# A change to a kernel

A Trainium2 kernel in raw Bass. Each change is traced through the code before it is run; then its result is given, and at the end why.

## The inputs

From the reference program:

~~~python
kernel_name = 'mk_sandwich_d4_jaxref_r8_53e42c'
~~~

The reference program's inputs, by name, type and shape:

~~~text
L0_attn_x: float32 [2, 1024, 512]
L0_attn_Wq: float32 [512, 16, 32]
L0_attn_bq: float32 [16, 32]
L0_attn_Wk: float32 [512, 16, 1]
L0_attn_bk: float32 [16, 1]
L0_attn_Wv: float32 [512, 16, 1]
L0_attn_bv: float32 [16, 1]
L0_ffn_gate_w: float32 [1792, 512]
L0_ffn_gate_su: float32 [1792, 4]
L0_ffn_gate_sv: float32 [4, 512]
L0_ffn_up_w: float32 [1792, 512]
L0_ffn_up_su: float32 [1792, 4]
L0_ffn_up_sv: float32 [4, 512]
L0_ffn_down_w: float32 [512, 1792]
L0_ffn_down_su: float32 [512, 4]
L0_ffn_down_sv: float32 [4, 1792]
L1_attn_Wqkv: float32 [512, 544]
L1_attn_Wo: float32 [512, 512]
L1_ffn_sign: float32 [512, 512]
L1_ffn_scale: float32 []
L2_attn_in_proj_w: float32 [10304, 512]
L2_attn_conv_weight: float32 [6144, 4]
L2_attn_conv_bias: float32 [6144]
L2_attn_dt_bias: float32 [64]
L2_attn_A_log: float32 [64]
L2_attn_D: float32 [64]
L2_attn_norm_weight: float32 [4096]
L2_attn_out_proj_w: float32 [512, 4096]
L2_ffn_scaling0: float32 [512]
L2_ffn_scaling2: float32 [512]
L2_ffn_scaling4: float32 [512]
L2_ffn_bias: float32 [512]
L2_ffn_w1_bits: int32 [512, 512]
L2_ffn_w3_bits: int32 [512, 512]
L3_attn_Wqkv: float32 [512, 384]
L3_attn_bqkv: float32 [384]
L3_attn_Wo: float32 [128, 512]
L3_attn_bo: float32 [512]
L3_ffn_gate_qweight: int32 [64, 1376]
L3_ffn_gate_scales: float16 [4, 1376]
L3_ffn_gate_zeros: int32 [4, 172]
L3_ffn_up_qweight: int32 [64, 1376]
L3_ffn_up_scales: float16 [4, 1376]
L3_ffn_up_zeros: int32 [4, 172]
L3_ffn_down_qweight: int32 [172, 512]
L3_ffn_down_scales: float16 [11, 512]
L3_ffn_down_zeros: int32 [11, 64]
~~~

## The kernel

This version passes the check below. Parts that the changes do not touch are left out, as marked.

~~~python
from contextlib import ExitStack, contextmanager
import numpy as np
import concourse.bass as bass
from concourse import mybir
F32 = mybir.dt.float32
F16 = mybir.dt.float16
I32 = mybir.dt.int32
ALU = mybir.AluOpType
ACT = mybir.ActivationFunctionType
AXX = mybir.AxisListType.X
ds = bass.ds
P = 128
TOK = 2048
NT = TOK // P
NB = 2
TPB = NT // NB
NG = 4
GT = NT // NG
GW = GT * P
C = 512
KT = C // P
EPS = 1e-5
WS = 64.0
ACTS = 64.0
H0, D0 = 32, 16
F0 = 1792 // P
RANK = 4
class Tally:
    def __init__(self, base=0):
        self.base, self.off = base, 0
# ... lines 31 to 34 left out
class Chain(Tally):
    def __init__(self, eng, sem):
        super().__init__()
        self.eng, self.sem = eng, sem
    def mark(self, ins):
        ins.then_inc(self.sem, 1)
        self.add()
        return self()
# ... lines 43 to 52 left out
        for (t, per), (base, off) in zip(tallies, outside):
# ... lines 54 to 57 left out
    for (t, per), (base, off) in zip(tallies, outside):
        t.base, t.off = base, off + n * per
def build(nc, A, start=0, stop=8):
    yb = 1 if start == 0 else 0
    ctx = ExitStack()
    with ctx:
        def sb(name, shape, dt):
            return ctx.enter_context(nc.sbuf_tensor(name, shape, dt))
        def sem(name):
            return ctx.enter_context(nc.semaphore(name))
# ... lines 68 to 79 left out
        def carve(at, shape, dt):
            n = int(np.prod(shape))
            words = n if dt in (F32, I32) else n // 2
            v = arena[:, at // 4:at // 4 + words]
            if dt is not F32:
                v = v.bitcast(dt)
            if len(shape) > 1:
                names = "abcd"[:len(shape)]
                v = v.rearrange(f"p ({' '.join(names)}) -> p {' '.join(names)}",
                                **{k: s for k, s in zip(names[1:], shape[1:])})
            return v
# ... lines 91 to 96 left out
        y_ready = sem("y_ready")
# ... lines 98 to 100 left out
        y_norm = sem("y_norm")
# ... lines 102 to 115 left out
        class Tail:
            @staticmethod
            def dve_y_stats(dve, ch, r, j, y):
                dve.wait_ge(y_ready, r + 1)
# ... lines 120 to 134 left out
            def act_y_norm(act, r, j, y):
                q = j % 2
                act.wait_ge(y_rs, r + 1)
                nc.scalar.activation(tmp[:, q, :], y, ACT.Identity, bias=rs[:, 0, q, 1:2],
                                     scale=rs[:, 0, q, 0:1]).then_inc(y_norm, 1)
            @staticmethod
            def dve_add(dve, r, t, j):
                dve.wait_ge(y_norm, r + 1)
# ... lines 143 to 163 left out
            def act_x_norm(act, n, t, j):
                q = j % 2
                act.wait_ge(x_rs, n + 1)
                nc.scalar.activation(xn[:, q, :], x[:, t, :], ACT.Identity, bias=rs[:, 1, q, 1:2],
                                     scale=rs[:, 1, q, 0:1]).then_inc(x_norm, 1)
# ... lines 169 to 185 left out
            def act_hi(act, n, t):
                act.wait_ge(x_tr, n + 1)
                nc.scalar.activation(xt_hi[:, :, ds(t * P, P)], ps_t[:, :, :], ACT.Copy).then_inc(xt_h, 1)
            @staticmethod
            def dve_lo(dve, n, t):
                dve.wait_ge(xt_h, n + 1)
                nc.vector.tensor_tensor(xt_lo[:, :, ds(t * P, P)], ps_t[:, :, :], xt_hi[:, :, ds(t * P, P)],
                                        ALU.subtract).then_inc(xt_ok, 1)
        def y_psum(j):
            return ps_y[:, j % 2, :]
        def dve_group(dve, ch, s, g, y=y_psum, last_layer=False, before=None, tiles=GT):
# ... lines 197 to 256 left out
        def pe_group(pe, s, g, y_tile, last_layer=False, late=2, tiles=GT):
# ... lines 258 to 292 left out
        FW = F0 * P
        gh = carve(0, [KT, FW], F16)
        gl = carve(14336, [KT, FW], F16)
        uh = carve(2 * 14336, [KT, FW], F16)
        ul = carve(3 * 14336, [KT, FW], F16)
        dh = carve(4 * 14336, [F0, C], F16)
        dl = carve(5 * 14336, [F0, C], F16)
# ... lines 300 to 312 left out
        def steps0():
# ... lines 314 to 326 left out
            for g in range(NG):
# ... lines 328 to 333 left out
                for q, part in enumerate(parts):
# ... lines 335 to 348 left out
        for m, (h_, l_) in enumerate(((gh, gl), (uh, ul))):
            for k in range(KT):
                for c in range(4):
                    chunks.append((m, k, slice(c * QW, (c + 1) * QW), h_[:, k, c * QW:(c + 1) * QW],
                                   l_[:, k, c * QW:(c + 1) * QW]))
        for f in range(F0):
            chunks.append((2, f, slice(0, C), dh[:, f, :], dl[:, f, :]))
# ... lines 356 to 364 left out
        w1_lo = sem("w1_lo")
        gate_ready = sem("gate_ready")
        up_ready = sem("up_ready")
        silu_ok = sem("silu_ok")
# ... lines 369 to 375 stand in the diff
                cols = ds(g * GW, GW)
                for f in range(F):
                    i = g * F + (base + f)
# ... lines 379 to 384 stand in the diff
                                     xt_lo[:, k, cols], k == 0, k == KT - 1)
                    last.then_inc(gate_ready, 1)
                    for k in range(KT):
                        last = three(pe, ps_g[:, b + 1, :], uh[:, k, fc], ul[:, k, fc], xt_hi[:, k, cols],
                                     xt_lo[:, k, cols], k == 0, k == KT - 1)
                    last.then_inc(up_ready, 1)
                if n_down and isinstance(g, int):
                    pe.wait_ge(w_ok, n_down)
                def y_tile(j):
                    r = g * GT + (NT * (s - yb) + j)
                    if j >= 2:
                        pe.wait_ge(y_norm, r - 1)
                    tok = slice(j * P, (j + 1) * P)
                    for f in range(F):
                        if j == 0:
                            pe.wait_ge(hid_lo, g * F + (base + f + 1))
                        last = three(pe, ps_y[:, j % 2, :], hh[:, f, tok], hl[:, f, tok], dh[:, f, :], dl[:, f, :],
                                     f == 0, f == F - 1)
                    last.then_inc(done or y_ready, 1)
                pe_group(pe, s, g, y_tile, last_layer, late=1)
            if n_down:
                group(0)
                with pe.Fori(0, NG - 1) as i:
                    group(i + 1)
            else:
                with pe.Fori(0, NG) as g:
                    group(g)
        def act_ffn(act, s, F, hh, base, eps, sg, hd, y=y_psum, last_layer=False, before=None, beside=None):
            def group(g):
                for f in range(F):
                    i = g * F + (base + f)
# ... lines 416 to 419 left out
                    nc.scalar.activation(sg[:, f % 2, :], ps_g[:, b, :], ACT.Silu, scale=1.0 / WS).then_inc(silu_ok, 1)
                    if f:
                        act.wait_ge(hid_ok, i)
                        nc.scalar.activation(hh[:, f - 1, :], hd[:, (f - 1) % 2, :], ACT.Copy).then_inc(hid_hi, 1)
                    if beside and isinstance(g, int):
                        beside(f)
                act.wait_ge(hid_ok, g * F + (base + F))
                nc.scalar.activation(hh[:, F - 1, :], hd[:, (F - 1) % 2, :], ACT.Copy).then_inc(hid_hi, 1)
                if last_layer:
                    act_group(act, s, g, eps, y, True, before(g) if before else None)
                else:
                    act_group_apart(act, s, g, eps, y, lambda j: None)
            if beside:
# ... lines 433 to 438 left out
        def dve_ffn(dve, ch, s, F, hh, hl, base, sg, hd, y=y_psum, last_layer=False, beside=None):
            def group(g):
                for f in range(F):
# ... lines 442 to 449 left out
                    if f:
                        dve.wait_ge(hid_hi, i)
                        nc.vector.tensor_tensor(hl[:, f - 1, :], hd[:, (f - 1) % 2, :], hh[:, f - 1, :],
                                                ALU.subtract).then_inc(hid_lo, 1)
                    if beside and isinstance(g, int):
                        beside(f)
                dve.wait_ge(hid_hi, g * F + (base + F))
                nc.vector.tensor_tensor(hl[:, F - 1, :], hd[:, (F - 1) % 2, :], hh[:, F - 1, :],
                                        ALU.subtract).then_inc(hid_lo, 1)
# ... lines 459 to 567 left out
        def tails2():
            at, s = {}, 0
# ... lines 570 to 575 left out
        def steps2():
            steps, r, rows = [], 0, 0
# ... lines 578 to 713 left out
        s5_raw = carve(64080, [2, KT, C], I32)
# ... lines 715 to 734 left out
        INTER = 1376
        F3 = -(-INTER // P)
        FW3 = F3 * P
        A7 = 0
        g7h = carve(A7, [KT, FW3], F16)
        g7l = carve(A7 + 11264, [KT, FW3], F16)
        u7h = carve(A7 + 2 * 11264, [KT, FW3], F16)
        u7l = carve(A7 + 3 * 11264, [KT, FW3], F16)
        d7h = carve(A7 + 4 * 11264, [F3, C], F16)
        d7l = carve(A7 + 5 * 11264, [F3, C], F16)
        hid7h = carve(67584, [F3, GW], F16)
        hid7l = carve(67584 + 11264, [F3, GW], F16)
# ... lines 747 to 769 stand in the diff
        a6_ql = carve(8192, [2, TOK], F16)
        a6_vh = carve(16384, [NT, D3], F16)
        a6_vl = carve(20480, [NT, D3], F16)
        a6_p = carve(24576, [2, S6], F32)
# ... lines 774 to 780 left out
        a6_bo = carve(49168, [C], F32)
        a6_qk = carve(51216, [3, GW], F32)
        a6_ph = carve(57360, [TPB, P], F16)
        a6_pl = carve(59408, [TPB, P], F16)
# ... lines 785 to 791 stand in the diff
        a6_pp = sem("a6_pp")
        a6_pf = sem("a6_pf")
        a6_pho = sem("a6_pho")
        a6_s = sem("a6_s")
# ... lines 796 to 798 left out
        a6_tho = sem("a6_tho")
        a6_tlo = sem("a6_tlo")
        a6_o = sem("a6_o")
        a6_oho = sem("a6_oho")
# ... lines 803 to 809 stand in the diff
        SC6 = float(np.float32(1.0) / np.sqrt(np.float32(D3)))
        def arena_free(eng, layer):
            if layer > start:
                if layer == 1:
                    eng.wait_ge(xt_ok, 2 * NT)
                else:
                    eng.wait_ge(y_ready, NT * (layer - start - yb))
        def on(layer):
            return start <= layer < stop
        def sp_x(sp):
            xin = A["L0_attn_x"].rearrange("b (t p) c -> p (b t) c", p=P)
            for q in range(4):
                sp.dma_start(x[:, q * 4:(q + 1) * 4, :], xin[:, q * 4:(q + 1) * 4, :]).then_inc(x_in[q], 16)
                if q == 0 and on(0):
# ... lines 824 to 826 left out
        def sp_l0_attn(sp):
# ... lines 828 to 830 left out
            row = lambda n, w: A[n].rearrange("a b -> (a b)").rearrange("(o n) -> o n", o=1).broadcast_to([P, w])
# ... lines 832 to 834 left out
        def sp_l0_ffn(sp):
            names = [("gate_wT", "gate_suT", "gate_sv"), ("up_wT", "up_suT", "up_sv"), ("down_wT", "down_svT", "down_su")]
            for i, (m, k, cols, _, _) in enumerate(chunks):
# ... lines 838 to 851 left out
        def sp_out(sp):
            xout = A["out"].rearrange("b (t p) c -> p (b t) c", p=P)
            for q in range(4):
                if stop > 1:
                    sp.wait_ge(x_new, (stop - start - yb - 1) * NT + (q + 1) * 4)
# ... lines 857 to 866 left out
        def pool_l0_ffn(pool):
            for i in range(len(chunks) + 1):
# ... lines 869 to 876 left out
                if i:
                    m, k, cols, h_, l_ = chunks[i - 1]
                    w = cols.stop - cols.start
                    pool.wait_ge(w1_hi, i)
                    nc.gpsimd.tensor_tensor(l_, we1[:, (i - 1) % 2, 0:w], h_, ALU.subtract).then_inc(w1_lo, 1)
        def pe_front(pe):
            pe.wait_ge(consts_ok, 5)
            for what, n in STEPS0:
# ... lines 885 to 892 left out
                elif what == "qkv":
                    if n == 0:
                        pe.wait_ge(a0_wh, 2)
                    pe.wait_ge(xt_ok, SEQ0.index(("x0", n * GT + GT - 1)) + 1)
# ... lines 897 to 907 left out
        def rank(pe, i):
            m, k, cols, _, _ = chunks[i]
# ... lines 910 to 922 left out
        def act_front(act):
            act.wait_ge(consts_ok, 5)
            for what, n in STEPS0:
# ... lines 926 to 930 left out
                elif what == "hi":
                    kind, i = SEQ0[n]
                    act.wait_ge(x_tr, n + 1)
                    nc.scalar.activation(xt_hi[:, :, ds(i * P, P)], psum[:, 6 + n % 2, :].rearrange("p (k c) -> p k c", k=KT),
                                         ACT.Copy).then_inc(xt_h, 1)
                elif what == "qkv" and n == 0:
                    act.wait_ge(a0_w, 2)
                    nc.scalar.activation(w0h, w0, ACT.Copy, scale=WS).then_inc(a0_wh, 1)
                elif what == "logits":
                    act.wait_ge(a0_lg, n + 2)
                    nc.scalar.activation(lg0, lg0, ACT.Exp, scale=float(D0) ** -0.5).then_inc(a0_ex, 1)
# ... lines 942 to 944 left out
                elif what == "chunk":
                    if n < len(chunks):
# ... lines 947 to 950 left out
                        nc.scalar.activation(rank1[:, n % 2, 0:w], ps_y[:, n % 2, 0:w], ACT.Copy,
                                             scale=WS).then_inc(w1_rk, 1)
                    if n:
                        m, k, cols, h_, l_ = chunks[n - 1]
                        w = cols.stop - cols.start
                        act.wait_ge(w1_eff, n)
                        nc.scalar.activation(h_, we1[:, (n - 1) % 2, 0:w], ACT.Copy).then_inc(w1_hi, 1)
        def act_l0_ffn(act):
            act_ffn(act, 1 - start, F0, hid_h, 0, epsc[:, 1:2], sg1, hd1)
        def dve_front(dve, ch):
            for what, n in STEPS0:
# ... lines 962 to 971 left out
                elif what == "lo":
                    kind, i = SEQ0[n]
                    dve.wait_ge(xt_h, n + 1)
                    nc.vector.tensor_tensor(xt_lo[:, :, ds(i * P, P)], psum[:, 6 + n % 2, :].rearrange("p (k c) -> p k c", k=KT),
                                            xt_hi[:, :, ds(i * P, P)], ALU.subtract).then_inc(xt_ok, 1)
# ... lines 977 to 981 left out
                elif what == "qkv":
                    if n == 0:
                        dve.wait_ge(a0_wh, 1)
                        nc.vector.scalar_tensor_tensor(out=w0l, in0=w0, scalar=WS, in1=w0h, op0=ALU.mult,
                                                       op1=ALU.subtract).then_inc(a0_wh, 1)
# ... lines 987 to 994 left out
                elif what == "logits":
                    ch.wait(ch())
                    ch.link(nc.vector.tensor_reduce(mx0, lg0, AXX, ALU.max))
                    nc.vector.tensor_tensor(lg0, lg0, mx0.unsqueeze(3).broadcast_to([P, GT, D0, D0]),
                                            ALU.subtract).then_inc(a0_lg, 1)
# ... lines 1000 to 1028 left out
        def sp_l1_attn(sp):
# ... lines 1030 to 1039 left out
            for what, p, *u in STEPS2:
                if what == "ring":
                    piece = RING2[p]
                    if piece == ("kp", piece[1], 1):
                        sp.wait_ge(a2_md, p + 3)
                        for rep, src in enumerate((a2_kh, a2_kl, a2_kh, a2_kl)):
                            sp.dma_start(a2_ks[piece[1]][rep * D2:(rep + 1) * D2], src[0:D2]).then_inc(a2_dma, 16)
# ... lines 1047 to 1056 left out
        def q_rows(sp, r, gg):
            sp.wait_ge(a2_md, r + 3)
            for h in range(8):
                for rep, src in enumerate((a2_qh, a2_qh, a2_ql, a2_ql)):
                    sp.dma_start(a2_qs[rep * D2:(rep + 1) * D2, h:H2:8, gg * GW:(gg + 1) * GW],
                                 src[h * D2:(h + 1) * D2]).then_inc(a2_dma, 16)
# ... lines 1063 to 1191 left out
        def act_l1_attn(act):
# ... lines 1193 to 1197 left out
            for what, p, *u in STEPS2:
                if what == "ring":
                    kind, *piece = RING2[p]
                    bank = psum[:, p % 3, :]
                    if kind == "kp":
# ... lines 1203 to 1206 left out
                        nc.scalar.activation(a2_kh[0:D2, gg * GW:(gg + 1) * GW], bank[0:D2, :], ACT.Copy,
                                             scale=1.0 / WS).then_inc(a2_khi, 1)
# ... lines 1209 to 1233 left out
                elif what == "turn_hi":
                    act.wait_ge(a2_tr, p + 1)
                    nc.scalar.activation(a2_ah.rearrange("p k c -> p (k c)"), ps_m, ACT.Copy,
                                         scale=ACTS).then_inc(a2_thi, 1)
# ... lines 1238 to 1383 left out
        QI, QS = 2 * KT, 3 * KT
# ... lines 1385 to 1448 left out
        def act_piece(act, gi, j):
            act.wait_ge(m4_ri[j % 2], (gi * (QS // 2) + (j // 2 + 1)) * 16)
            q = j % QS
            if q < QI:
                v = nc.scalar.activation(m4_wh[:, q % KT, q // KT * SW:(q // KT + 1) * SW], m4_raw[:, j % 2, :], ACT.Copy,
                                         scale=WS)
            else:
                v = nc.scalar.activation(m4_wh[:, q - QI, IW:], m4_raw[:, j % 2, 0:C], ACT.Copy,
                                         scale=m4_nw[:, q - QI:q - QI + 1])
# ... lines 1458 to 1560 left out
        def before(act, gi, x, q):
# ... lines 1562 to 1804 left out
        def pool_l2_attn(pool):
# ... lines 1806 to 1808 left out
            def spread(gi, j):
                n = gi * CG + j
                heads = [a[:, ds(gi * HG + j * HS, HG)].unsqueeze(2) for a in (m4_ah, m4_al)]
                pool.wait_ge(m4_sp, n * 3 + 1)
                alone(pool)
                for q in range(2):
                    nc.gpsimd.tensor_tensor(m4_ar[:, q], heads[q].broadcast_to([P, HG, P]),
                                            m4_le.unsqueeze(1).broadcast_to([P, HG, P]), ALU.mult).then_inc(m4_ak, 1)
                pool.wait_ge(m4_sp, n * 3 + 2)
                alone(pool)
                for q in range(2):
                    nc.gpsimd.tensor_tensor(m4_ab[:, q].rearrange("p (h c) -> p h c", c=PS),
                                            heads[q].broadcast_to([P, HG, PS]),
                                            m4_on[:, 0:PS].unsqueeze(1).broadcast_to([P, HG, PS]),
                                            ALU.mult).then_inc(m4_ak, 1)
# ... lines 1824 to 1828 left out
            def slot(gi, x, c):
# ... lines 1830 to 1844 left out
                nc.gpsimd.tensor_tensor(m4_yl, sg, m4_yh, ALU.subtract).then_inc(m4_ylo, 1)
# ... lines 1846 to 2011 left out
        def out_proj(pe, gi, j, after=None):
# ... lines 2013 to 2028 left out
        def late_steps():
            first = 2 * NT
            y_slot = {(u if u < first else u + 1): u for u in range(3 * NT)}
            x_stats = {u + 2: u for u in range(first)}
            x_late = {u + 1: u for u in range(first, 3 * NT)}
            x_scale = {u + 2: u for u in range(3 * NT)}
# ... lines 2035 to 2041 stand in the diff
                a = t - first
                attend, ahead = 0 <= a < NT, 0 <= a + 1 < NT
                u, v, z = y_slot.get(t, -1), x_stats.get(t, -1), x_scale.get(t, -1)
                late, w = x_late.get(t, -1), planes.get(t, -1)
# ... lines 2046 to 2065 left out
                if t in prep:
                    add(prep[t], 0)
# ... lines 2068 to 2079 left out
                if u >= 0:
                    add("y_scale", u)
                    add("y_norm", u)
# ... lines 2083 to 2116 left out
        Y5, X5 = NT * (4 - start - yb), NT * (5 - start)
        def y_of(u):
            return (m4_acc[:, u, :] if u < NT else s5_y[:, u % 2, :] if u < 2 * NT else a6_y[u % 2])
# ... lines 2120 to 2125 left out
        def sp_late(sp):
            sp.wait_ge(m4_ok, GS * CG + 1)
            row = lambda n, a, w: A[n][a:a + w].rearrange("(o n) -> o n", o=1).broadcast_to([P, w])
# ... lines 2129 to 2131 left out
            sp.dma_start(s5_raw[:, 1], A["w3T"].rearrange("(k p) n -> p k n", p=P)).then_inc(s5_in, 16)
            sp.dma_start(s5_s4, row("L2_ffn_scaling4", 0, C)).then_inc(s5_in, 16)
            sp.dma_start(s5_b, row("L2_ffn_bias", 0, C)).then_inc(s5_in, 16)
            sp.dma_start(a6_raw, A["L3_attn_Wqkv"].rearrange("(k p) n -> p k n", p=P)).then_inc(a6_in, 16)
# ... lines 2136 to 2141 stand in the diff
            nc.gpsimd.tensor_tensor(rs[:, 1, u % 2, 0:1], sd[:, 1, u % 2:u % 2 + 1], epsc[:, 4:5],
                                    ALU.pow).then_inc(x_sd, 1)
        def pool_late(pool):
            pool.wait_ge(x_back, 32)
            for what, u, *f in STEPS5:
                q = u % 2
                r, n = u + Y5, u + X5
                if what == "stats":
                    v = f[0]
                    if u >= 0:
                        pool.wait_ge(y_norm, r - 1)
# ... lines 2153 to 2159 left out
                elif what == "add":
                    pool.wait_ge(y_norm, r + 1)
                    nc.gpsimd.tensor_tensor(x[:, u % NT, :], x[:, u % NT, :], tmp[:, q, :], ALU.add).then_inc(x_new, 1)
                elif what == "biased":
                    pool.wait_ge(s5_sm, u + 1)
                    nc.gpsimd.tensor_tensor(s5_y[:, q, :], s5_y[:, q, :], s5_b, ALU.add).then_inc(y_ready, 1)
                elif what == "k_lo" and f[0] < 2:
                    g, f = u, f[0]
                    pool.wait_ge(a6_pho, 3 * g + f + 1)
                    nc.gpsimd.tensor_tensor(a6_ql[:, f, g * GW:(g + 1) * GW], a6_qk[:, f, :],
                                            a6_qh[:, f, g * GW:(g + 1) * GW], ALU.subtract).then_inc(a6_qlo, 1)
        def act_late(act):
            for what, u, *f in STEPS5:
                q = u % 2
                r, n = u + Y5, u + X5
                if what == "y_norm":
# ... lines 2176 to 2180 left out
                elif what == "hi":
                    act.wait_ge(x_tr, n + 1)
                    nc.scalar.activation(xt_hi[:, :, (u % NT) * P:(u % NT + 1) * P],
                                         psum[:, x_bank(u), :].rearrange("p (k c) -> p k c", k=KT),
                                         ACT.Copy).then_inc(xt_h, 1)
                elif what == "rest":
                    act.wait_ge(s5_wf, KT)
                    nc.scalar.activation(s5_w1h, s5_w1, ACT.Copy).then_inc(s5_hi, 1)
                elif what == "w6":
                    act.wait_ge(a6_in, 64)
                    nc.scalar.activation(a6_wh, a6_raw, ACT.Copy, scale=WS).then_inc(a6_who, 1)
                    nc.scalar.activation(a6_oh, a6_rwo, ACT.Copy, scale=WS).then_inc(a6_who, 1)
                elif what == "h_hi":
# ... lines 2194 to 2197 left out
                    nc.scalar.activation(s5_hh[g % 2][:, f, :], psum[:, f % 2, :], ACT.Copy,
                                         scale=s5_s2[:, f:f + 1]).then_inc(s5_hhi, 1)
                elif what == "plain":
# ... lines 2201 to 2207 left out
                    nc.scalar.activation(a6_qk[:, f, :], psum[:, k_bank(g, f), :], ACT.Identity, bias=a6_b[:, f:f + 1],
                                         scale=1.0 / WS).then_inc(a6_pf, 1)
                elif what == "k_hi":
                    g, f = u, f[0]
                    if f < 2:
                        act.wait_ge(a6_pf, 3 * g + f + 1)
                        nc.scalar.activation(a6_qh[:, f, g * GW:(g + 1) * GW], a6_qk[:, f, :],
                                             ACT.Copy).then_inc(a6_pho, 1)
                    else:
                        act.wait_ge(a6_vt, g + 1)
                        nc.scalar.activation(a6_vh[:, g * GT:(g + 1) * GT, :],
                                             psum[:, k_bank(g, f), :].rearrange("p (j d) -> p j d", j=GT),
                                             ACT.Copy).then_inc(a6_pho, 1)
                elif what == "exp":
# ... lines 2222 to 2224 left out
                    nc.scalar.activation(a6_p[:, q, :], psum[:, pair(u):pair(u) + 2, :].rearrange("p a b -> p (a b)"),
                                         ACT.Exp, bias=a6_mx[:, q, 1:2], scale=SC6,
                                         accum_out=a6_mx[:, q, 2:3]).then_inc(a6_e, 1)
                elif what == "p_hi":
# ... lines 2229 to 2231 left out
                    nc.scalar.activation(a6_ph.rearrange("p a b -> p (a b)"), psum[:, 6:8, :].rearrange("p a b -> p (a b)"),
                                         ACT.Copy).then_inc(a6_tho, 1)
                elif what == "o_hi":
# ... lines 2235 to 2237 left out
                    nc.scalar.activation(a6_th, psum[:, pair(u), 0:P], ACT.Copy).then_inc(a6_oho, 1)
        def low_plane(dve, u):
            tok = slice((u % NT) * P, (u % NT + 1) * P)
            dve.wait_ge(xt_h, u + X5 + 1)
            nc.vector.tensor_tensor(xt_lo[:, :, tok], psum[:, x_bank(u), :].rearrange("p (k c) -> p k c", k=KT),
                                    xt_hi[:, :, tok], ALU.subtract).then_inc(xt_ok, 1)
        def dve_late(dve, ch):
            for what, u, *f in STEPS5:
                q = u % 2
                r, n = u + Y5, u + X5
                if what == "stats":
                    v = f[0]
                    if u >= 0:
                        if u == 0:
                            dve.wait_ge(m4_ok, GS * CG + 1)
                        if u < NT:
                            dve.sem_inc(y_ready, 1)
                        dve.wait_ge(y_ready, r + 1)
                        alone(dve)
                        y_raw = ch.mark(nc.vector.bn_stats(st6[:, 0, q, :], y_of(u)))
                    if v >= 0:
                        dve.wait_ge(x_new, v + Y5 + 1)
# ... lines 2260 to 2265 left out
                    if v >= 0:
                        ch.wait(x_raw)
                        alone(dve)
                        x_raw = ch.mark(nc.vector.bn_aggr(mv[:, 1, v % 2, :], st6[:, 1, v % 2, :]))
                    if u >= 0:
                        ch.wait(y_raw)
                        nc.vector.tensor_scalar(sd[:, 0, q:q + 1], mv[:, 0, q, 1:2], 1.0,
                                                float(EPS * WS ** 2) if u < NT else float(EPS),
# ... lines 2274 to 2278 left out
                elif what == "late_stats":
# ... lines 2280 to 2282 left out
                    x_raw = ch.mark(nc.vector.bn_stats(st6[:, 1, q, :], x[:, u % NT, :]))
# ... lines 2284 to 2300 left out
                elif what == "w1":
                    dve.wait_ge(s5_in, 96)
                    nc.vector.tensor_scalar(s5_w1, s5_raw[:, 0], 2.0, -1.0, ALU.mult, ALU.add).then_inc(s5_w, 1)
                elif what == "scale":
                    dve.wait_ge(s5_w, 1)
                    for k in range(KT):
                        nc.vector.tensor_scalar(s5_w1[:, k, :], s5_w1[:, k, :], s5_s0[:, k:k + 1], WS, ALU.mult,
                                                ALU.mult).then_inc(s5_wf, 1)
                elif what == "rest":
# ... lines 2310 to 2312 left out
                    nc.vector.tensor_tensor(s5_w1l, s5_w1, s5_w1h, ALU.subtract).then_inc(s5_w, 1)
                elif what == "w6":
                    dve.wait_ge(a6_who, 2)
                    nc.vector.scalar_tensor_tensor(out=a6_wl, in0=a6_raw, scalar=WS, in1=a6_wh, op0=ALU.mult,
# ... lines 2317 to 2322 stand in the diff
                    nc.vector.scalar_tensor_tensor(out=s5_hl[g % 2][:, f, :], in0=psum[:, f % 2, :], scalar=s5_s2[:, f:f + 1],
                                                   in1=s5_hh[g % 2][:, f, :], op0=ALU.mult,
                                                   op1=ALU.subtract).then_inc(s5_hlo, 1)
                elif what == "scaled":
                    dve.wait_ge(s5_w, 3)
                    dve.wait_ge(s5_p, u + 1)
                    if u >= 2:
                        dve.wait_ge(y_norm, u + NT + Y5 - 1)
                    nc.vector.tensor_tensor(s5_y[:, q, :], psum[:, 6 + q, :], s5_s4, ALU.mult).then_inc(s5_sm, 1)
                elif what == "k_lo" and f[0] == 2:
                    g = u
                    dve.wait_ge(a6_pho, 3 * g + 3)
                    nc.vector.tensor_tensor(a6_vl[:, g * GT:(g + 1) * GT, :],
                                            psum[:, k_bank(g, 2), :].rearrange("p (j d) -> p j d", j=GT),
                                            a6_vh[:, g * GT:(g + 1) * GT, :], ALU.subtract).then_inc(a6_vlo, 1)
                elif what == "maximum":
                    dve.wait_ge(a6_s, u + 1)
                    ch.link(nc.vector.tensor_reduce(a6_mx[:, q, 0:1],
                                                    psum[:, pair(u):pair(u) + 2, :].rearrange("p a b -> p (a b)"),
                                                    AXX, ALU.max))
                    nc.vector.tensor_scalar(a6_mx[:, q, 1:2], a6_mx[:, q, 0:1], -SC6, None, ALU.mult).then_inc(a6_m, 1)
                elif what == "p_lo":
                    dve.wait_ge(a6_tho, u + 1)
                    nc.vector.tensor_tensor(a6_pl.rearrange("p a b -> p (a b)"), psum[:, 6:8, :].rearrange("p a b -> p (a b)"),
# ... lines 2347 to 2360 stand in the diff
                    nc.vector.scalar_tensor_tensor(out=a6_y[q], in0=psum[:, pair(u) + 1, :], scalar=a6_mx[:, q, 4:5],
                                                   in1=a6_bo, op0=ALU.mult, op1=ALU.add).then_inc(y_ready, 1)
        def pe_late(pe):
            pe.wait_ge(m4_ok, GS * CG + 1)
            for what, u, *f in STEPS5:
                r, n = u + Y5, u + X5
# ... lines 2367 to 2426 left out
                elif what == "scores":
                    b, tok = u // TPB, slice(u * P, (u + 1) * P)
                    if u < 2:
                        pe.wait_ge(s5_hlo, NG * KT)
                        pe.wait_ge(a6_pf, 6)
                    else:
                        pe.wait_ge(y_ready, Y5 + 2 * NT + u - 1)
# ... lines 2434 to 2452 left out
                        last = three(pe, psum[:, pair(u), 0:P], a6_vh[:, b * TPB + k, :], a6_vl[:, b * TPB + k, :],
                                     a6_ph[:, k, :], a6_pl[:, k, :], k == 0, k == TPB - 1)
                    last.then_inc(a6_o, 1)
                elif what == "out":
# ... lines 2457 to 2516 stand in the diff
                    act.wait_ge(p7_y, g * GT + (j + 1))
                    if j >= 2:
                        act.wait_ge(y_norm, g * GT + (NT * (7 - start - yb) + j - 1))
                    nc.scalar.activation(y7[:, j % 2, :], ps_y[:, j % 2, :], ACT.Copy,
# ... lines 2521 to 2531 stand in the diff
            sp_x(sp)
            if on(1):
                sp_l0_ffn(sp)
            if on(2):
                sp_l1_attn(sp)
            if on(3):
                sp_l1_ffn(sp)
            if on(4):
                sp_l2_attn(sp)
            if on(5):
                sp_late(sp)
            if on(7):
# ... lines 2544 to 2546 left out
        def _(pool):
            ch = Chain(pool, pool_seq)
            pool_consts(pool, ch)
            if on(1):
                pool_l0_ffn(pool)
            if on(2):
                pool_l1_attn(pool)
            if on(4):
                pool_l2_attn(pool)
            if on(5):
                pool_late(pool)
        @block.tensor
        def _(pe):
            pe_front(pe)
            if on(1):
                pe_l0_ffn(pe)
            if on(2):
                pe_l1_attn(pe)
            if on(3):
                pe_l1_ffn(pe)
            if on(4):
                pe_l2_attn(pe)
            if on(5):
                pe_late(pe)
            if on(7):
                pe_l3_ffn(pe)
        @block.scalar
        def _(act):
            ch = Chain(act, act_seq)
            act_front(act)
            if on(1):
# ... lines 2578 to 2589 left out
        def _(dve):
# ... lines 2591 to 2674 left out
    A = {k: nc.dram_tensor(k, a.shape, mybir.dt.from_np(a.dtype), kind="ExternalInput").ap()
         for k, a in arrays.items()}
# ... lines 2677 to 2679 left out
~~~

## The check

Each version is built for the chip and then run in the instruction-level simulator with its race detector on. The run must end, and the outputs must be finite and agree with the reference within bounds. A version can fail by a data race, a semaphore race, a deadlock, NaN or inf, wrong values, a read of memory that it has not written, or a refusal by the build. The simulator fills memory that was never written with NaN and refuses most reads of bytes that still belong to an earlier tile.

## Change 1, to the kernel above

~~~diff
--- before.py
+++ after.py
@@ -369,7 +369,8 @@
         hid_ok = sem("hid_ok")
         hid_hi = sem("hid_hi")
         hid_lo = sem("hid_lo")
-        def pe_ffn(pe, s, F, gh, gl, uh, ul, dh, dl, hh, hl, w_ok, n_w, base, done=None, last_layer=False, n_down=None):
+        def pe_ffn(pe, s, F, gh, gl, uh, ul, dh, dl, hh, hl, w_ok, n_w, base, done=None, last_layer=False, n_down=None,
+                   n_block=None):
             pe.wait_ge(w_ok, n_w)
             def group(g):
                 pe.wait_ge(xt_ok, g * GT + (NT * s + GT))
@@ -379,6 +380,8 @@
                     b = 2 * (f % 2)
                     if f >= 2:
                         pe.wait_ge(hid_ok, i - 1)
+                    if n_block and isinstance(g, int):
+                        pe.wait_ge(w_ok, n_block(f))
                     fc = slice(f * P, (f + 1) * P)
                     for k in range(KT):
                         last = three(pe, ps_g[:, b, :], gh[:, k, fc], gl[:, k, fc], xt_hi[:, k, cols],
@@ -747,23 +750,28 @@
         sg7 = carve(90112, [2, GW], F32)
         hd7 = carve(94208, [2, GW], F32)
         y7 = carve(98304, [2, C], F16)
-        q7 = carve(100352, [2, INTER], I32)
-        w7 = carve(100352 + 11008, [INTER], F32)
-        z7p = carve(116864, [172], I32)
-        z7 = carve(116864 + 688, [172, 8], I32)
-        s7 = carve(123056, [INTER], F16)
-        sh7 = carve(125808, [1], I32)
+        BW7 = 3 * P
+        q7 = carve(100352, [2, KT * BW7], I32)
+        w7 = carve(112640, [KT * BW7], F32)
+        z7 = carve(118784, [KT * BW7], I32)
+        s7 = carve(124928, [KT * BW7], F16)
+        sh7 = sb("sh7", [P, 1], I32)[:, :]
+        zw7 = carve(117360, [172], I32)
+        zu7 = carve(118048, [172, 8], I32)
         q7_in = [sem("q7_in0"), sem("q7_in1")]
         z7_in = sem("z7_in")
-        sh7_in = sem("sh7_in")
         q7_done = sem("q7_done")
+        z7_open = sem("z7_open")
+        z7_moved = sem("z7_moved")
         w7_f = sem("w7_f")
         w7_h = sem("w7_h")
         w7_l = sem("w7_l")
         p7_y = sem("p7_y")
         mats7 = [("gate", g7h, g7l, INTER), ("up", u7h, u7l, INTER), ("down", d7h, d7l, C)]
-        pieces7 = [(m, k, 16) for m in range(2) for k in range(KT)] + \
+        blocks7 = [(c * BW7, min(BW7, INTER - c * BW7)) for c in range(-(-INTER // BW7))]
+        pieces7 = [(m, c, 16) for c in range(len(blocks7)) for m in range(2)] + \
                   [(2, k, 16 if k < F3 - 1 else (INTER - (F3 - 1) * P) // 8) for k in range(F3)]
+        NB7 = 2 * len(blocks7)
         D3 = C // 4
         S6 = TPB * P
         a6_qh = carve(0, [2, TOK], F16)
@@ -785,7 +793,7 @@
         a6_th = carve(61456, [P], F16)
         a6_tl = carve(61712, [P], F16)
         a6_mx = carve(61968, [2, 6], F32)
-        a6_y = [carve(62016, [C], F32), carve(134016, [C], F32)]
+        a6_y = [carve(62016, [C], F32), carve(32768, [C], F32)]
         a6_in = sem("a6_in")
         a6_wok = sem("a6_wok")
         a6_who = sem("a6_who")
@@ -803,7 +811,6 @@
         a6_olo = sem("a6_olo")
         a6_yp = sem("a6_yp")
         a6_inv = sem("a6_inv")
-        a6_rd = sem("a6_rd")
         a6_qlo = sem("a6_qlo")
         a6_vlo = sem("a6_vlo")
         a6_vt = sem("a6_vt")
@@ -2035,7 +2042,7 @@
             planes = {u + 3: u for u in range(first)}
             hidden = {(7, 11, 18, 22)[g] + f: (g, f) for g in range(NG) for f in range(KT)}
             project = {(24, 28, 31, 35)[g] + f: (g, f) for g in range(NG) for f in range(3)}
-            prep = {2: "w1", 3: "scale", 4: "rest", 5: "w6"}
+            prep = {2: "w1", 3: "scale", 4: "rest", 5: "w6", 15: "z7"}
             steps = []
             add = lambda *s: steps.append(s)
             for t in range(3 * NT + 4):
@@ -2136,6 +2143,7 @@
             sp.dma_start(a6_rwo, A["L3_attn_Wo"]).then_inc(a6_in, 16)
             sp.dma_start(a6_b, A["bqkv_p"]).then_inc(a6_in, 16)
             sp.dma_start(a6_bo, row("L3_attn_bo", 0, C)).then_inc(a6_in, 16)
+            sp_zeros7(sp)
         def x_power(pool, u):
             pool.wait_ge(x_norm, u + X5 - 1)
             pool.wait_ge(x_mv, u + X5 + 1)
@@ -2317,6 +2325,8 @@
                                                    op1=ALU.subtract).then_inc(a6_wok, 1)
                     nc.vector.scalar_tensor_tensor(out=a6_ol, in0=a6_rwo, scalar=WS, in1=a6_oh, op0=ALU.mult,
                                                    op1=ALU.subtract).then_inc(a6_wok, 1)
+                elif what == "z7":
+                    dve_zeros7(dve)
                 elif what == "h_lo":
                     g, f = u, f[0]
                     dve.wait_ge(s5_hhi, g * KT + f + 1)
@@ -2347,14 +2357,14 @@
                                             a6_ph.rearrange("p a b -> p (a b)"), ALU.subtract).then_inc(a6_tlo, 1)
                 elif what == "o_lo":
                     dve.wait_ge(a6_e, u + 1)
-                    nc.vector.reciprocal(a6_mx[:, q, 3:4], a6_mx[:, q, 2:3]).then_inc(a6_rd, 1)
+                    nc.vector.reciprocal(a6_mx[:, q, 3:4], a6_mx[:, q, 2:3]).then_inc(a6_inv, 1)
                     dve.wait_ge(a6_oho, u + 1)
                     nc.vector.tensor_tensor(a6_tl, psum[:, pair(u), 0:P], a6_th, ALU.subtract).then_inc(a6_olo, 1)
-                    dve.wait_ge(a6_rd, u + 1)
+                    dve.wait_ge(a6_inv, 2 * u + 1)
                     nc.vector.tensor_scalar(a6_mx[:, q, 4:5], a6_mx[:, q, 3:4], 1.0 / WS, None,
                                             ALU.mult).then_inc(a6_inv, 1)
                 elif what == "y_out":
-                    dve.wait_ge(a6_inv, u + 1)
+                    dve.wait_ge(a6_inv, 2 * u + 2)
                     dve.wait_ge(a6_yp, u + 1)
                     if u >= 2:
                         dve.wait_ge(y_norm, u + 2 * NT + Y5 - 1)
@@ -2457,60 +2467,103 @@
                     pe.wait_ge(a6_olo, u + 1)
                     last = three(pe, psum[:, pair(u) + 1, :], a6_th, a6_tl, a6_oh, a6_ol, True, True)
                     last.then_inc(a6_yp, 1)
+        zeros7 = A["out"].rearrange("b t c -> (b t c)")
+        zeros7_gu = zeros7[0:2 * KT * INTER].rearrange("(r n) -> r n", n=INTER)
+        zeros7_d = zeros7[2 * KT * INTER:2 * KT * INTER + F3 * C].rearrange("(r n) -> r n", n=C)
+        def sp_zeros7(sp):
+            sp.dma_start(zw7[0:KT], A["L3_ffn_gate_zeros"]).then_inc(z7_moved, 16)
+            sp.dma_start(zw7[KT:2 * KT], A["L3_ffn_up_zeros"]).then_inc(z7_moved, 16)
+            sp.dma_start(zw7[32:32 + F3, 0:C // 8], A["L3_ffn_down_zeros"]).then_inc(z7_moved, 16)
+            sp.dma_start(sh7, A["shifts"]).then_inc(z7_moved, 16)
+            sp.wait_ge(z7_open, 2)
+            sp.dma_start(zeros7_gu, zu7[0:2 * KT].rearrange("p a b -> p (a b)").bitcast(F32)).then_inc(z7_moved, 16)
+            sp.dma_start(zeros7_d, zu7[32:32 + F3, 0:C // 8].rearrange("p a b -> p (a b)").bitcast(F32)).then_inc(z7_moved, 16)
+        def dve_zeros7(dve):
+            dve.wait_ge(z7_moved, 64)
+            for a, b, w in ((0, 2 * KT, INTER // 8), (32, 32 + F3, C // 8)):
+                for j in range(8):
+                    v = nc.vector.tensor_scalar(zu7[a:b, 0:w, j], zw7[a:b, 0:w], 4 * j, 15, ALU.logical_shift_right,
+                                                ALU.bitwise_and)
+                v.then_inc(z7_open, 1)
+        def part7(i):
+            m, c, rows = pieces7[i]
+            _, h_, l_, _ = mats7[m]
+            n = rows * 8
+            if m < 2:
+                at, w = blocks7[c]
+                wide = lambda t: t[:, 0:KT * w].rearrange("p (k n) -> p k n", k=KT)
+                return n, wide, h_[:, :, at:at + w], l_[:, :, at:at + w]
+            return n, (lambda t: t[0:n, 0:C]), h_[0:n, c, :], l_[0:n, c, :]
         def sp_l3_ffn(sp):
-            sp.wait_ge(y_ready, NT * (6 - start - yb))
-            sp.dma_start(sh7, A["shifts"]).then_inc(sh7_in, 16)
-            for i, (m, k, rows) in enumerate(pieces7):
-                name, _, _, w = mats7[m]
+            sp.wait_ge(y_norm, Y5 + 2 * NT)
+            sp.wait_ge(z7_moved, 96)
+            for i, (m, c, rows) in enumerate(pieces7):
+                name = mats7[m][0]
                 if i >= 2:
                     sp.wait_ge(q7_done, i - 1)
                 qw = A[f"L3_ffn_{name}_qweight"]
-                for j in range(8):
-                    sp.dma_start(q7[j:rows * 8:8, i % 2, 0:w], qw[16 * k:16 * k + rows, :]).then_inc(q7_in[i % 2], 16)
+                sc = A[f"L3_ffn_{name}_scales"]
+                if m < 2:
+                    at, w = blocks7[c]
+                    src = qw.rearrange("(k r) n -> r k n", r=16)[:, :, at:at + w]
+                    for j in range(8):
+                        sp.dma_start(q7[j:P:8, i % 2, 0:KT * w].rearrange("p (k n) -> p k n", k=KT), src).then_inc(q7_in[i % 2], 16)
+                    zs = zeros7_gu[m * KT:(m + 1) * KT, at:at + w]
+                    ss = sc[:, at:at + w]
+                    wide = lambda t: t[:, 0:KT * w].rearrange("p (k n) -> p k n", k=KT)
+                    spread = lambda v: v.unsqueeze(0).broadcast_to([P, KT, w])
+                else:
+                    for j in range(8):
+                        sp.dma_start(q7[j:rows * 8:8, i % 2, 0:C], qw[16 * c:16 * c + rows, :]).then_inc(q7_in[i % 2], 16)
+                    zs = zeros7_d[c:c + 1, :]
+                    ss = sc[c:c + 1, :]
+                    wide = lambda t: t[:, 0:C]
+                    spread = lambda v: v.broadcast_to([P, C])
+                if i:
+                    sp.wait_ge(q7_done, i)
+                sp.dma_start(wide(z7.bitcast(F32)), spread(zs)).then_inc(z7_in, 16)
                 if i:
                     sp.wait_ge(w7_f, i)
-                sp.dma_start(z7p[:, 0:w // 8], A[f"L3_ffn_{name}_zeros"][k:k + 1, :].broadcast_to([P, w // 8])).then_inc(z7_in, 16)
-                sp.dma_start(s7[:, 0:w], A[f"L3_ffn_{name}_scales"][k:k + 1, :].broadcast_to([P, w])).then_inc(z7_in, 16)
+                sp.dma_start(wide(s7), spread(ss)).then_inc(z7_in, 16)
         def dve_l3_ffn(dve, ch):
             for t in (g7h, g7l, u7h, u7l):
                 nc.vector.memset(t[:, :, INTER:FW3], 0.0).then_inc(w7_l, 1)
             for t in (d7h, d7l):
                 nc.vector.memset(t[96:P, F3 - 1, :], 0.0).then_inc(w7_l, 1)
-            dve.wait_ge(sh7_in, 16)
             def piece(i):
-                m, k, rows = pieces7[i]
-                _, h_, l_, w = mats7[m]
-                n = rows * 8
-                word = q7[0:n, i % 2, 0:w]
-                dve.wait_ge(z7_in, 32 * (i + 1))
-                for j in range(8):
-                    v = nc.vector.tensor_scalar(z7[:, 0:w // 8, j], z7p[:, 0:w // 8], 4 * j, 15, ALU.logical_shift_right,
-                                                ALU.bitwise_and)
-                ch.mark(v)
+                n, view, high, low = part7(i)
+                word, w = view(q7[:, i % 2]), view(w7)
                 dve.wait_ge(q7_in[i % 2], 128 * (i // 2 + 1))
                 ch.link(nc.vector.tensor_scalar(word, word, sh7[0:n, :], 15, ALU.logical_shift_right, ALU.bitwise_and))
                 if i:
                     dve.wait_ge(w7_l, 6 + i)
-                z = z7[0:n, 0:w // 8, :].rearrange("p a b -> p (a b)")
-                nc.vector.scalar_tensor_tensor(out=w7[0:n, 0:w], in0=word, scalar=1.0, in1=z, op0=ALU.subtract,
+                dve.wait_ge(z7_in, 32 * (i + 1))
+                nc.vector.scalar_tensor_tensor(out=w, in0=word, scalar=1.0, in1=view(z7), op0=ALU.subtract,
                                                op1=ALU.subtract).then_inc(q7_done, 1)
                 dve.wait_ge(q7_done, i + 1)
-                nc.vector.scalar_tensor_tensor(out=w7[0:n, 0:w], in0=w7[0:n, 0:w], scalar=WS, in1=s7[0:n, 0:w],
-                                               op0=ALU.mult, op1=ALU.mult).then_inc(w7_f, 1)
+                nc.vector.scalar_tensor_tensor(out=w, in0=w, scalar=WS, in1=view(s7), op0=ALU.mult,
+                                               op1=ALU.mult).then_inc(w7_f, 1)
                 dve.wait_ge(w7_h, i + 1)
-                nc.vector.tensor_tensor(l_[0:n, k, 0:w], w7[0:n, 0:w], h_[0:n, k, 0:w], ALU.subtract).then_inc(w7_l, 1)
-            for i in range(2 * KT):
+                nc.vector.tensor_tensor(low, w, high, ALU.subtract).then_inc(w7_l, 1)
+            def beside(f):
+                for i in beside7(f):
+                    piece(i)
+            for i in range(2):
                 piece(i)
             dve_ffn(dve, ch, 7 - start, F3, hid7h, hid7l, F0 * NG if on(1) else 0, sg7, hd7,
-                    y=lambda j: y7[:, j % 2, :], last_layer=True, beside=lambda f: piece(2 * KT + f))
+                    y=lambda j: y7[:, j % 2, :], last_layer=True, beside=beside)
+        def beside7(f):
+            todo = {0: (2, 3), 2: (4,), 3: (5,), 5: (6,), 6: (7,)}.get(f, ())
+            return todo + {1: (8,), 4: (9,), 7: (10, 11), 8: (12, 13), 9: (14, 15), 10: (16, 17, 18)}.get(f, ())
         def act_l3_ffn(act):
             def piece(i):
-                m, k, rows = pieces7[i]
-                _, h_, l_, w = mats7[m]
-                n = rows * 8
+                n, view, high, low = part7(i)
                 act.wait_ge(w7_f, i + 1)
-                nc.scalar.activation(h_[0:n, k, 0:w], w7[0:n, 0:w], ACT.Copy).then_inc(w7_h, 1)
-            for i in range(2 * KT):
+                nc.scalar.activation(high, view(w7), ACT.Copy).then_inc(w7_h, 1)
+            def beside(f):
+                for i in beside7(f):
+                    piece(i)
+            for i in range(2):
                 piece(i)
             def to_f16(g):
                 def go(j):
@@ -2521,11 +2574,11 @@
                                          scale=1.0 / (WS * ACTS)).then_inc(y_ready, 1)
                 return go
             act_ffn(act, 7 - start, F3, hid7h, F0 * NG if on(1) else 0, epsc[:, 0:1], sg7, hd7,
-                    y=lambda j: y7[:, j % 2, :], last_layer=True, before=to_f16,
-                    beside=lambda f: piece(2 * KT + f))
+                    y=lambda j: y7[:, j % 2, :], last_layer=True, before=to_f16, beside=beside)
         def pe_l3_ffn(pe):
-            pe_ffn(pe, 7 - start, F3, g7h, g7l, u7h, u7l, d7h, d7l, hid7h, hid7l, w7_l, 6 + 2 * KT,
-                   F0 * NG if on(1) else 0, done=p7_y, last_layer=True, n_down=6 + len(pieces7))
+            pe_ffn(pe, 7 - start, F3, g7h, g7l, u7h, u7l, d7h, d7l, hid7h, hid7l, w7_l, 8,
+                   F0 * NG if on(1) else 0, done=p7_y, last_layer=True, n_down=6 + len(pieces7),
+                   n_block=lambda f: 6 + 2 * (f // 3) + 2)
         block = ctx.enter_context(nc.Block())
         @block.sync
         def _(sp):
~~~

### Trace

1. Hunks in diff order.
 - `pe_ffn`: new argument `n_block`, and a wait on `w_ok` per `f` in an integer group.
 - Carves: `q7` [2,1536] I32, `w7` [1536] F32, `z7` [1536] I32, `s7` [1536] F16, `sh7` as its own tensor, `zw7`, `zu7`; semaphores `z7_open` and `z7_moved` added, `sh7_in` removed; `blocks7`, `pieces7`, `NB7`.
 - `a6_y[1]` moves from 134016 to 32768; `a6_rd` is removed.
 - `prep` gains step 15, "z7"; `sp_late` calls `sp_zeros7`; `dve_late` handles "z7".
 - `o_lo`/`y_out` count on `a6_inv` twice per `u`.
 - New `sp_zeros7`, `dve_zeros7`, `part7`; the `out` DRAM tensor serves as scratch for the zeros.
 - `sp_l3_ffn`, DVE and ACT `piece`, new `beside7`, and `pe_l3_ffn` with thresholds 8 and `n_block`.

2. Shapes. `BW7` = 384, INTER = 1376, so `blocks7` = (0,384), (384,384), (768,384), (1152,224). `pieces7` has indices 0..7 = (gate c0), (up c0), (gate c1), (up c1), (gate c2), (up c2), (gate c3), (up c3), then 8..18 = down k 0..10, the last with 12 rows, hence 96 partitions. That gives 19 pieces. `q7[j:P:8, ...]` names 16 partitions with dims [16, KT, w], and `src` is [16, 4, w]: they match. Partition 8r+j of block k holds word row 16k+r, as before.

3. Bytes. `q7` is 100352 + 12288 = 112640, `w7` to 118784, `z7` to 124928, `s7` to 128000. These meet without overlap. `zw7` is 117360..118048 and `zu7` 118048..123552, which lie over `w7` and `z7`. Can their later writers run early? The stores from `zu7` raise `z7_moved` from 64 to 96, and `sp.wait_ge(z7_moved, 96)` stands before the first layer-7 load; DVE writes `w7` only after those loads. That pair is ordered. What else of layers 4 to 6 lives at 117360..123552 is in left-out lines, as is what occupies 32768..34816 beside `a6_y[1]`; `a6_p` ends exactly at 32768.

4. `z7_moved`. Four loads bring 64; DVE waits 64, so all four have landed. The stores are issued only after `z7_open` reaches 2, which follows that wait, so no store's increments can fill the 64. The two `zu7` views start at partitions 0 and 32, and input and output share the same start partition each time. The operation is the same shift-and-mask on I32 in SBUF as before. Each `z7_open` increment hangs on the eighth instruction of its group on the in-order DVE queue.

5. `a6_inv`. For u = 0: reciprocal gives 1, wait 1, scale gives 2, `y_out` waits 2. For u = 1: 3, wait 3, then 4, wait 4. For u = 15: 31, then 32. The increments are all from DVE in program order. Any other waiter is not in the printed lines.

6. PE thresholds. `w7_l` is 6 after the memsets. n_w = 8 covers pieces 0 and 1. `n_block(f)` is 8 for f 0..2, 10 for 3..5, 12 for 6..8, 14 for 9 and 10. These count pieces by number of increments, not by index. If the pieces ran in index order, 10 would mean pieces 2 and 3 are done, and so on. Is the order the index order?

7. DVE order from `beside7`. f=0: (2, 3). f=1: todo is empty, and the second dict gives (8,). f=2: (4,). f=3: (5,). f=4: (9,). f=5: (6,). f=6: (7,). f=7: (10, 11). So the DVE order is 0, 1, 2, 3, 8, 4, 5, 9, 6, 7, 10, ... ACT follows the same list. SP loops over `enumerate(pieces7)`, which is 0, 1, 2, ..., 18. The orders part at the fifth piece.

8. SP by hand, with DVE having done 0..3.
 - After piece 3, `q7_done` = 4 and `w7_f` = 4.
 - SP i=4: waits `q7_done` 3, eight loads to `q7[.,0]`, waits `q7_done` 4, z load, waits `w7_f` 4, s load. All pass.
 - SP i=5: waits `q7_done` 4, passes, eight loads to slot 1. Then `if i: sp.wait_ge(q7_done, i)` asks for 5. That needs a fifth piece on DVE.

9. DVE by hand at f=1, `piece(8)`. First wait: `dve.wait_ge(q7_in[i % 2], 128 * (i // 2 + 1))` = `q7_in[0]` >= 640. Increments on `q7_in[0]` so far are from pieces 0, 2 and 4: 3 * 128 = 384. Pieces 6 and 8 would be needed for 640, and SP has not reached them, standing at i=5 for `q7_done` >= 5. `q7_done` is incremented only by the first `scalar_tensor_tensor` in `piece`, which lies behind the DVE wait. So SP waits for DVE and DVE for SP.

10. Could DVE fail to reach `piece(8)`? `beside` is called under `if beside and isinstance(g, int)`, and `pe_ffn` runs `group(0)` with an integer g; the end of `dve_ffn` is left out, but without an integer group the pieces past 1 would never run and `n_block(3)` = 10 and `n_down` = 25 would hang PE instead. Either way nothing frees the wait. For f=0 the chain runs: PE needs 8, and pieces 0 and 1 give 8; DVE and ACT both do 2 and 3. At f=1 ACT waits `w7_f` >= 9 for piece 8, also never met with `w7_f` at 4.

11. `z7_in` and the index-based waits. `w7_l` >= 6 + 8 = 14 inside `piece(8)` would also fail, since only 10 is reached by then. Three separate waits in one piece therefore demand index order. For pieces in index order the z and s loads are sound: the z load of i+1 waits `q7_done` i+1, after the read of `z7`, and the s load waits `w7_f` i+1.

12. Scratch in `out`: the DRAM stores complete before `z7_moved` 96, and the reads follow it. The final `sp_out` write follows x updates that depend on the finished FFN, though its lines are partly left out. Nothing certain arises there.

13. Weighing. The hidden arena layout leaves an earlier race possible but not shown. The certain fault on every schedule is the stall at f=1 of group 0 in the last FFN: DVE on `q7_in[0]` >= 640 with 384 present, SP on `q7_done` >= 5 with 4 present. The forecast is a deadlock.

Verdict before the run: it deadlocks (chance of passing: 2 in 100).

### Result

The version deadlocked.

~~~text
DeadlockException: Deadlock detected!
simulate(): machine quiescent with 7 timeline(s) still parked — deadlock:
  Core 0: DVE waits for SP, SP waits for DVE.
  The program has branches, so an instruction said to be still to come may never run.
  Core 0: DVE is stuck at I-30457 (TensorScalarPtr, kernel.py:2537): q7_in0 (Sem225) is 384 and must be >= 640. SP I-647 (DMACopy, kernel.py:2510) would add 16, but comes 2 instructions after I-643, where SP is stuck; 55 more instructions would add to it.
  Core 0: SP is stuck at I-643 (DMACopy, kernel.py:2524): q7_done (Sem228) is 4 and must be >= 5. DVE I-30461 (TensorScalarPtr, kernel.py:2541) would add 1, but comes 2 instructions after I-30457, where DVE is stuck; 14 more instructions would add to it.
  Core 0: ACT is stuck at I-22987 (Activation, kernel.py:2562): w7_f (Sem231) is 4 and must be >= 9. DVE I-30463 (TensorScalarPtr, kernel.py:2544) would add 1, but comes 3 instructions after I-30457, where DVE is stuck; 14 more instructions would add to it.
  Core 0: PE is stuck at I-16675 (EventSemaphore, just before kernel.py:264): hid_ok (Sem143) is 58 and must be >= 59. DVE I-30469 (TensorScalarPtr, kernel.py:451) would add 1, but comes 6 instructions after I-30457, where DVE is stuck; 19 more instructions would add to it.
  Core 0: PL is stuck at I-30919 (EventSemaphore, just after kernel.py:2150): barrier_Pool_Activation_PE_DVE_SP_gather (Sem96) is 0 and must be >= 4. SP I-30916 (Drain, just after kernel.py:866) would add 1, but comes 137 instructions after I-643, where SP is stuck; 3 more instructions would add to it.
~~~

## Trying a fix

Steps 7 to 9 found this: `beside7(1)` sends DVE to `piece(8)`, so DVE waits for `q7_in0` 640 at 384, while SP at piece 5 waits for `q7_done` 5 at 4. ACT's `w7_f` 9 is the same skip. A repair can make `beside7` follow SP's index order.

~~~diff
--- before.py
+++ after.py
@@ -2554,6 +2554,6 @@
                     y=lambda j: y7[:, j % 2, :], last_layer=True, beside=beside)
         def beside7(f):
-            todo = {0: (2, 3), 2: (4,), 3: (5,), 5: (6,), 6: (7,)}.get(f, ())
-            return todo + {1: (8,), 4: (9,), 7: (10, 11), 8: (12, 13), 9: (14, 15), 10: (16, 17, 18)}.get(f, ())
+            todo = {0: (2, 3), 1: (4,), 2: (5,), 3: (6,), 4: (7,)}.get(f, ())
+            return todo + {5: (8,), 6: (9,), 7: (10, 11), 8: (12, 13), 9: (14, 15), 10: (16, 17, 18)}.get(f, ())
         def act_l3_ffn(act):
             def piece(i):
~~~

DVE and ACT now take pieces 0 to 18 in SP's order, so each index-based count is reached. Blocks 1, 2 and 3 finish at f = 0, 2 and 4, before PE asks for 10, 12 and 14 at f = 3, 6 and 9; all 19 give 25 for `n_down`. The remaining risk is a fault the stall hid in later pieces, or a race on the reused bytes or on the `out` scratch. The counts printed all close, so a pass is likely. Chance of passing: 87 in 100.

The patched version passed the check.

The run confirms that both engines finish all 19 pieces and that no second fault appears in this check; the patched version was not run on a chip. The patch cures the fault. It keeps the 17 pieces beside the eleven steps, but gives up the early placing of down pieces 8 and 9, now at f = 5 and 6 instead of 1 and 4. Reordering `pieces7` instead, with `n_block` recounted and `beside7` rewritten to the new indices, would be another place to mend.

## Why change 1 failed

Waits computed from a piece index hold only if every engine takes the pieces in that index order. SP loads by `enumerate(pieces7)`, and DVE and ACT must follow it. Before the change they did: `piece(i)` over `range(2 * KT)`, then `piece(2 * KT + f)`.

The rule comes from the code and the message. The cycle consists of real semaphore waits, so a chip would hang too; not run.

The trace in hindsight. The forecast was right, and steps 7 to 9 decided it. Step 11 undercounts in "Three separate waits in one piece therefore demand index order": `q7_in`, `w7_l` and `z7_in` do demand it, but so do the waits on `q7_done` and `w7_h`, so DVE's `piece` has five such waits, all set by `i`. Its 14 against 10 on `w7_l` holds. Steps 3, 10 and 12 rested partly on left-out lines. The pass of the patched version, which keeps the carves, the scratch in `out` and the moved `a6_y`, settles those doubts for the simulator only.

To carry over. When a change reorders the pieces one engine consumes while waits are computed from the piece index, list the order on each engine side by side and compare every count at the first place where they part.
